# A change to a kernel

A Trainium2 kernel in raw Bass. Each change is traced through the code before it is run; then its result is given, and at the end why.

## The inputs

From the reference program:

~~~python
kernel_name = 'mk_gnn_resnorm_d4_gnn_r8_49c298'
~~~

The reference program's inputs, by name, type and shape:

~~~text
x: float32 [12500, 32]
src: int32 [412500]
dst: int32 [412500]
edge_attr_32: float32 [412500, 32]
edge_weight: float32 [412500]
L1_gnn_eps: float32 [5]
L1_gnn_W1: float32 [5, 32, 32]
L1_gnn_b1: float32 [5, 32]
L1_gnn_W2: float32 [5, 32, 32]
L1_gnn_b2: float32 [5, 32]
L2_gnn_weight: float32 [32, 32]
L3_gnn_w_src: float32 [32]
L3_gnn_w_tgt: float32 [32]
L3_gnn_gate_bias: float32 [1]
~~~

## The kernel

This version passes the check below. Parts that the changes do not touch are left out, as marked.

~~~python
from contextlib import ExitStack
import concourse.bass as bass
from concourse import mybir
F32 = mybir.dt.float32
BF16 = mybir.dt.bfloat16
F8 = mybir.dt.float8e4
I32 = mybir.dt.int32
ALU = mybir.AluOpType
ACT = mybir.ActivationFunctionType
X = mybir.AxisListType.X
P = 128
D = 32
G = 62
EC = P * G
HB = 98
NP = HB * P
BG = 14
BPC = HB // BG
# ... lines 19 to 21 left out
REC = D + 1
WIN = 256
YA = D + 1
BANK = 512
# ... lines 26 to 34 left out
        self.turn, self.slot = turn, slot
        self.number = 2 * turn + slot
class Block:
    layout = (BPC, BG)
    def __init__(self, turn, place):
# ... lines 40 to 42 left out
        self.number = self.per_turn * turn + place
# ... lines 44 to 46 left out
        self.slot = place % 2
        self.h0 = self.n * self.b
        self.n = min(self.n, HB - self.h0)
        self.hs = slice(self.h0, self.h0 + self.n)
# ... lines 51 to 56 left out
def build_program(nc, x, src, dst, edge_attr, edge_weight, eps, w1, b1, w2, b2, w_lin, w_src, w_tgt,
# ... lines 58 to 63 left out
    BLOCKS = NCH * BPC
# ... lines 65 to 74 left out
    slot_dram = [nc.dram_tensor(f"slot_table{c}", (ROWS + EC, REC), F32, kind="Internal").ap() for c in range(NCH)]
    row_dram = nc.dram_tensor("row_table", (NCH, 2, HB, P), BF16, kind="Internal").ap()
    near_dram = nc.dram_tensor("source_marks", (NCH, P, HB * P // 2), BF16, kind="Internal").ap()
    far_dram = nc.dram_tensor("target_marks", (NCH, BPC, P, BG * P), BF16, kind="Internal").ap()
# ... lines 79 to 83 left out
    z_dram = nc.dram_tensor("sum_table", (NT, REC), F32, kind="Internal").ap()
    with ExitStack() as ctx:
# ... lines 86 to 89 left out
        banks = ctx.enter_context(nc.psum_tensor("banks", [P, 8, BANK], F32))
# ... lines 91 to 95 left out
        iota_d = sb("iota_d", [P, WIN, 2], BF16)
        iota_r = sb("iota_r", [P, P, 2], BF16)
        zeros = sb("zeros", [P, BG * REC // 2])
# ... lines 99 to 107 left out
        recs = sb("recs", [P, 2, G, REC], F32, early)
# ... lines 109 to 117 left out
        earlier = sb("earlier", [P, G, P], BF16, sort)
# ... lines 119 to 140 left out
        before = sb("before", [P, 2, 31, HB, 2], BF16, sort)
# ... lines 142 to 146 left out
        rec_in = sb("rec_in", [P, BPC, BG, REC], F32, mid)
# ... lines 148 to 153 left out
        left = sb("left", [P, 2, BG, D], F32, mid)
# ... lines 155 to 160 left out
        far_now = sb("far_now", [P, 2, BG * P], BF16, late)
# ... lines 162 to 164 left out
        hot_td = sb("hot_td", [P, 2, 2, BG * P], BF16, late)
        hot_d3 = sb("hot_d3", [P, 2, BG // 2, WIN, 2], BF16, late)
        hot_s = hot_d3[:, :, :, 0:P, :]
        total3 = sb("total3", [P, 2, BG, D], F32, late)
        left3 = sb("left3", [P, 2, BG, D], F32, late)
        msg_z = sb("msg_z", [P, 2, BG, 3 * D + 1], BF16, late)
        msg3 = msg_z[:, :, :, 0:3 * D]
# ... lines 172 to 176 left out
        deg = sb("deg", [P, HB], F32, late)
        dis = sb("dis", [P, HB], F32, late)
        late.close()
        class NodeRoom:
            def __init__(self, big, small):
                flat = big[:, :].bitcast(F32)
                self.hs = flat[:, 0:HB * D].rearrange("p (b f) -> p b f", f=D)
# ... lines 184 to 200 left out
        class GeneralRoom:
            def __init__(self, words):
                at = [0]
                def take(n, dt=F32):
                    at[0] += n
                    piece = words[0:TILE, at[0] - n:at[0]]
                    return piece if dt is F32 else piece.bitcast(dt)
                self.ends = take(2 * QUAD, I32).rearrange("p (a j) -> p a j", a=2)
                self.attr = take(QUAD * D).rearrange("p (j f) -> p j f", f=D)
                self.weight = take(QUAD)
                self.got, self.got2 = take(D + 2), take(D + 2)
                self.key, self.dump, self.count, self.logit, self.moved = (take(1), take(1), take(1), take(1),
                                                                           take(1))
                self.target = take(1, I32)
                self.wide, self.same, self.lower = take(TILE), take(TILE), take(TILE)
                self.msg, self.totals = take(REC), take(REC)
        gen = GeneralRoom(agg)
        near8, hot_far = near3[:, :].bitcast(F8), dl_bc[:, :].bitcast(F8).rearrange("p (b k m) -> p b k m", b=BPC, k=2)
        halves = lambda blk: slice(blk.across.start // 2, blk.across.stop // 2)
        room01 = NodeRoom(lo_bc, hot_d)
        room23 = NodeRoom(dl_bc, hot_d3)
        rooms = (room01, room01, room23, room23)
        grid = banks[:, :, :].rearrange("p c n -> p (c n)")[:, 0:HB * D].rearrange("p (b f) -> p b f", f=D)
        def far(bank, first, n):
# ... lines 225 to 230 stand in the diff
        made, numbered, edges_in, x_in, cleared = (sem("made"), sem("numbered"), sem("edges_in"),
                                                   sem("x_in"), sem("cleared"))
        lows_made, lows_turned, base_made, base_spread, digits_made = (
            sem("lows_made"), sem("lows_turned"), sem("base_made"), sem("base_spread"), sem("digits_made"))
        hot_h_made, grouped, group_copied, prefixed, prefix_copied = (
            sem("hot_h_made"), sem("grouped"), sem("group_copied"), sem("prefixed"), sem("prefix_copied"))
        ranked, moved_made, moved_done, lodl_made, rows_turned, rows_copied = (
            sem("ranked"), sem("moved_made"), sem("moved_done"), sem("lodl_made"), sem("rows_turned"),
            sem("rows_copied"))
        rows_out = [sem(f"rows_out{s}") for s in (0, 1)]
        recs_in = [sem(f"recs_in{s}") for s in (0, 1)]
        slots_zeroed = [sem(f"slots_zeroed{s}") for s in (0, 1)]
        scattered = [sem(f"scattered{s}") for s in (0, 1)]
        staged, spent = sem("staged"), sem("spent")
        worst_made, worst_summed, flagged = sem("worst_made"), sem("worst_summed"), sem("flagged")
        hot_t_made = [sem(f"hot_t_made{q}") for q in range(4)]
        hot_d_made = [sem(f"hot_d_made{q}") for q in range(4)]
        gathered = [sem(f"gathered{q}") for q in range(4)]
        taken = [sem(f"taken{q}") for q in range(4)]
        first_made = {q: sem(f"first_made{q}") for q in (1, 2, 3)}
        rest_made = {q: sem(f"rest_made{q}") for q in (1, 2, 3)}
        second_made = {q: sem(f"second_made{q}") for q in (1, 2, 3)}
        msg_made = {q: sem(f"msg_made{q}") for q in (1, 2, 3)}
# ... lines 254 to 256 left out
        far_kept, far_out = sem("far_kept"), [sem(f"far_out{s}") for s in (0, 1)]
        lo_in = [sem(f"lo_in{r}") for r in range(SBPC)]
        rec_back = [sem(f"rec_back{r}") for r in range(BPC)]
        dl_in = [sem(f"dl_in{r}") for r in range(BPC)]
# ... lines 261 to 301 left out
        def sweep(eng):
            with eng.Fori(0, TURNS - 1) as i:
                for place in range(14):
                    yield Block(i, place), 14
            for place in range(14):
                yield Block(TURNS - 1, place), 13 - place
# ... lines 308 to 313 left out
        def straight():
            for n in range(BLOCKS):
                yield Block(n // 14, n % 14), BLOCKS - 1 - n
# ... lines 317 to 327 left out
        def node_view(table, cols):
            return table[0:NP, cols].rearrange("(l h) f -> l h f", h=HB)
# ... lines 330 to 334 left out
        def _(sp):
# ... lines 336 to 347 left out
            def zero_slots(number, zeroed):
                sp.dma_start(slot_dram[number][0:ROWS, :].rearrange(
                    "(p r) q -> p (r q)", p=P).rearrange("p (a w) -> p a w", a=BG),
                    zeros[:, :].unsqueeze(1).to_broadcast([P, BG, BG * REC // 2])
# ... lines 352 to 406 left out
            def load_params(layer):
                room = rooms[layer]
                if layer == 1:
# ... lines 410 to 416 left out
                    sp.dma_start(room.b2_all, b2[last_layer:last_layer + 1, :].to_broadcast([P, D])
                                 ).then_inc(params_in[1], 16)
                    sp.dma_start(room.scale, row(eps)[:, last_layer:last_layer + 1].to_broadcast([P, 1])
                                 ).then_inc(params_in[1], 16)
                if layer == 2:
# ... lines 422 to 425 left out
                    sp.dma_start(room.vec_src, row(w_src).to_broadcast([P, D])).then_inc(params_in[2], 16)
                    sp.dma_start(room.vec_tgt, row(w_tgt).to_broadcast([P, D])).then_inc(params_in[2], 16)
                    sp.dma_start(room.bias, row(gate_bias).to_broadcast([P, 1])).then_inc(params_in[2], 16)
# ... lines 429 to 435 left out
            def load_dl(blk):
                sp.dma_start(dl_bc[:, blk.across],
                             row_dram[bass.ds(blk.chunk, 1), 1, blk.h0:blk.h0 + BG, :]
                             .rearrange("c h r -> c (h r)").to_broadcast([P, BG * P])
# ... lines 440 to 447 left out
            def store_far(blk):
                wait_alone(sp, far_kept, 2 * blk.number + 6)
                sp.dma_start(far_dram[bass.ds(blk.chunk, 1), blk.b, :, :].rearrange("c p s -> (c p) s"),
                             far_now[:, blk.slot, :]).then_inc(far_out[blk.slot], 16)
# ... lines 452 to 462 left out
            def fast():
# ... lines 464 to 470 left out
                for k in range(BPC):
                    load_dl(first.ahead(k))
                for blk, more in sweep(sp):
                    if blk.b == 1 and more >= BPC - 1:
                        sp.wait_ge(taken[2], blk.number)
                        load_chunk(0, blk.chunk + 1, 1 - blk.par)
                    if more >= BPC:
                        sp.wait_ge(hot_t_made[2], 2 * blk.number + 2)
                        load_dl(blk.ahead(BPC))
# ... lines 480 to 489 left out
                for k in range(BPC):
                    load_near(first.ahead(k))
                    load_far(first.ahead(k))
                for blk, more in sweep(sp):
                    if blk.b == 1 and more >= BPC - 1:
                        sp.wait_ge(taken[3], blk.number)
                        load_chunk(1, blk.chunk + 1, 1 - blk.par)
                    if more >= BPC:
                        wait_alone(sp, gathered[3], blk.number + 3)
                        load_near(blk.ahead(BPC))
                        load_far(blk.ahead(BPC))
# ... lines 501 to 514 left out
            def general():
                for layer in range(4):
                    sp.dma_start(z_dram.rearrange("(p a) q -> p a q", p=P),
                                 zeros[:, 0:REC].unsqueeze(1).to_broadcast([P, NT // P, REC])).then_inc(z_zeroed, 16)
                    load_tiles(layer)
                    sp.wait_ge(tiles_done, layer + 1)
                    sp.dma_start(rooms[layer].hs, node_view(z_dram, slice(0, D))).then_inc(z_back, 16)
                    if layer == 2:
                        with nc.allow_non_contiguous_dma(reason="one word per node"):
                            sp.dma_start(deg[:, :].unsqueeze(2), node_view(z_dram, slice(D, D + 1))
# ... lines 525 to 531 left out
                    if layer == 2:
                        sp.dma_start(node_view(y_dram, slice(0, D)), room23.hs).then_inc(stored[2], 16)
                        with nc.allow_non_contiguous_dma(reason="one word per node"):
                            sp.dma_start(node_view(y_dram, slice(D, D + 1)), room23.a.unsqueeze(2)
                                         ).then_inc(stored[2], 16)
                            sp.dma_start(node_view(y_dram, slice(D + 1, D + 2)), room23.b.unsqueeze(2)
# ... lines 538 to 542 left out
        def _(pool):
# ... lines 544 to 554 left out
            for tile, pattern, base, mult in (
                    (part_col[:, 0:1], [[0, 1]], 0, 1), (part_col[:, 1:2], [[0, 1]], 1, 1),
                    (part_col[:, 2:3], [[0, 1]], 1 + P, 1), (iota_h[:, :, :], [[1, HB], [0, 2]], 0, 0),
                    (iota_r[:, :, :], [[1, P], [0, 2]], 0, 0), (iota_d[:, :, :], [[1, WIN], [0, 2]], 1, 0), (edge_no[:, :], [[1, G]], 0, G)):
                pool.iota(tile, pattern=pattern, base=base, channel_multiplier=mult,
                          allow_small_or_imprecise_dtypes=True).then_inc(numbered, 1)
            def scatter_chunk(c, loads):
                pool.wait_ge(ranked, c.number + 1)
                pool.wait_ge(recs_in[c.slot], 16 * (len(SPANS) + 1) * c.turn + 16 * loads)
                if c.turn == 0:
                    pool.wait_ge(slots_zeroed[c.slot], 16)
                else:
                    pool.wait_ge(slots_zeroed[0], tables_zeroed((c.number - 2) // BATCH))
                pool.tensor_copy(idx_now[:, c.slot, :], idx[:, c.number, :]).then_inc(staged, 1)
                pool.tensor_copy(recs[:, c.slot, :, D], w_now[:, c.slot, :]).then_inc(staged, 1)
                pool.wait_ge(staged, 2 * c.number + 2)
                for g in range(G):
                    pool.indirect_dma_start(
                        out=slot_dram[c.number], out_offset=bass.IndirectOffsetOnAxis(ap=idx_now[:, c.slot, g:g + 1], axis=0),
                        in_=recs[:, c.slot, g, :], in_offset=None).then_inc(scattered[c.slot], 16)
                    if g % RUN == RUN - 1:
                        pool.wait_ge(scattered[c.slot], 16 * (G * c.turn + g + 1))
                    if g + 1 in (16, 32, 48):
                        pool.sem_inc(spent, 1)
            for number in range(NCH):
                scatter_chunk(Chunk(number // 2, number % 2), 4 if number == NCH - 1 else len(SPANS) + 1)
            for slot in (0, 1):
                pool.wait_ge(scattered[slot], 16 * G * TURNS)
            def sum_targets():
                for blk, more in straight():
                    left, second = left3[:, blk.slot], msg_z[:, blk.slot, :, D + 1:2 * D + 1]
                    pool.wait_ge(rest_made[2], blk.number + 1)
                    pool.tensor_copy(second, left).then_inc(second_made[2], 1)
                    pool.wait_ge(second_made[2], blk.number + 1)
                    pool.tensor_tensor(msg_z[:, blk.slot, :, 2 * D + 1:3 * D + 1], left, second, ALU.subtract
                                       ).then_inc(msg_made[2], 1)
            def sum_gated():
                for blk, more in straight():
                    pool.wait_ge(second_made[3], blk.number + 1)
                    pool.tensor_tensor(msg3[:, blk.slot, :, 2 * D:3 * D], left3[:, blk.slot],
                                       msg3[:, blk.slot, :, D:2 * D], ALU.subtract).then_inc(msg_made[3], 1)
            def fast():
                sum_targets()
                sum_gated()
            def general():
                pool.affine_select(out=gen.lower, in_=ones[0:TILE, 0:TILE], compare_op=ALU.is_gt, fill=0.0,
                                   base=0, pattern=[[-1, TILE]], channel_multiplier=1).then_inc(gen_ready, 1)
                pool.iota(gen.dump, pattern=[[0, 1]], base=NP, channel_multiplier=1,
                          allow_small_or_imprecise_dtypes=True).then_inc(gen_ready, 1)
                for layer in range(4):
                    table = general_tables[layer]
                    cols = table.shape[1]
                    half, past = layer // 2, 16 * QUADS * (layer % 2)
                    if layer:
                        pool.wait_ge(stored[layer - 1], 48 if layer == 3 else 16)
                    pool.wait_ge(z_zeroed, 16 * (layer + 1))
                    with pool.Fori(0, QUADS) as t:
                        wait_alone(pool, ends_in[layer], 32 * t + 32)
                        for j in range(QUAD):
                            near = 1 if layer == 2 else 0
                            pool.indirect_dma_start(
                                out=gen.got[:, 0:cols], out_offset=None, in_=table,
                                in_offset=bass.IndirectOffsetOnAxis(ap=gen.ends[:, near, j:j + 1], axis=0)
                            ).then_inc(rows_got[half][j], 16)
                            if layer == 3:
                                pool.indirect_dma_start(
                                    out=gen.got2[:, 0:cols], out_offset=None, in_=table,
# ... lines 622 to 631 left out
        across = lambda v: v.unsqueeze(2).to_broadcast([P, HB, D])
        along = lambda v: v.unsqueeze(1).to_broadcast([P, HB, D])
        @block.vector
        def _(dve):
# ... lines 636 to 662 left out
            v.scalar_tensor_tensor(out=lo[:, :, :], in0=digit[:, :, :], scalar=1.0, in1=under[:, :, :], op0=ALU.add,
                                   op1=ALU.subtract)
# ... lines 665 to 671 left out
            v.tensor_tensor(spread[:, :], base_col[:, 1:2], base_col[:, 0:1], ALU.subtract)
# ... lines 673 to 678 left out
            v.scalar_tensor_tensor(out=dl[:, :, :], in0=dst_n[:, :, :], scalar=1.0,
                                   in1=base_all[:, :].unsqueeze(2).to_broadcast([P, NCH, G]),
                                   op0=ALU.add, op1=ALU.subtract)
            dve.drain()
            v.tensor_copy(banks[:, 7, 0:HB], words_of(iota_h))
            v.tensor_copy(banks[:, 7, HB:HB + P], words_of(iota_r))
# ... lines 685 to 688 left out
            by_h = lambda t: t.unsqueeze(2).to_broadcast([P, 31, HB, 2])
            def make_hot_h(c):
                v.tensor_tensor(hot_h[:, c.slot], by_h(pairs(hi, c)),
                                far_h.unsqueeze(1).to_broadcast([P, 31, HB, 2]), ALU.is_equal
                                ).then_inc(hot_h_made, 1)
            def rank_chunk(c):
# ... lines 695 to 723 left out
                v.tensor_tensor(hot_r[:, :, :, :], rank_bf[:, :, :].unsqueeze(2).to_broadcast([P, 31, P, 2]),
                                far_r.unsqueeze(1).to_broadcast([P, 31, P, 2]), ALU.is_equal)
# ... lines 726 to 737 left out
            v.tensor_scalar(flag[:, 0:1], banks[0:1, 7, BANK - 1:BANK], 1.0, None, ALU.min)
            dve.drain().then_inc(flagged, 1)
            def split(parts_of, rest):
                for q in range(3):
                    v.tensor_copy(parts_of(q), rest)
                    dve.drain()
                    if q < 2:
                        v.tensor_tensor(rest, rest, parts_of(q), ALU.subtract)
                        dve.drain()
            def nodes(layer, sums, fast):
                room = rooms[layer]
                if layer == 1:
# ... lines 750 to 757 left out
                    v.scalar_tensor_tensor(out=room.hs, in0=xs[:, :, :], scalar=room.scale, in1=sums,
                                           op0=ALU.mult, op1=ALU.add)
                    dve.drain().then_inc(inner_made[1], 1)
                    for g, blocks in enumerate(groups):
                        dve.wait_ge(projected[1], g + 1)
                        n = len(blocks)
                        v.tensor_tensor(room.hs[:, blocks[0]:blocks[0] + n, :],
                                        room.b2_all.unsqueeze(1).to_broadcast([P, n, D]),
# ... lines 766 to 768 left out
                    v.scalar_tensor_tensor(out=xs[:, :, :], in0=room.hs, scalar=0.0, in1=xs[:, :, :],
                                           op0=ALU.max, op1=ALU.add)
                if layer == 2:
                    v.memset(room.wt, 0.0).then_inc(params_cleared[2], 1)
                    v.tensor_scalar(stat[:, :], deg[:, :], 1.0, None, ALU.min)
                    v.tensor_scalar(dis[:, :], deg[:, :], 1.0, None, ALU.max)
# ... lines 775 to 785 left out
                if layer == 3:
                    if fast:
                        dve.wait_ge(turned[3], 1)
                    v.tensor_tensor(room.hs, across(dis[:, :]), sums, ALU.mult)
                    dve.drain()
                    v.tensor_tensor(xs[:, :, :], xs[:, :, :], room.hs, ALU.add)
                if layer == 0:
                    if fast:
                        dve.wait_ge(turned[0], 1)
                    v.tensor_tensor(xs[:, :, :], xs[:, :, :], sums, ALU.add)
# ... lines 796 to 800 left out
                v.tensor_tensor(xs[:, :, :], xs[:, :, :], across(stat[:, :]), ALU.subtract)
# ... lines 802 to 810 left out
                if layer < 2 and fast:
                    v.tensor_copy(room.hs, xs[:, :, :])
# ... lines 813 to 815 left out
                    split(lambda q: parts[:, :, q, :], room.hs)
                if layer == 2:
# ... lines 818 to 823 left out
                    v.tensor_tensor(room.hs, xs[:, :, :], across(dis[:, :]), ALU.mult)
# ... lines 825 to 829 left out
                    if fast:
# ... lines 831 to 834 left out
                        split(lambda q: parts3[:, :, q, 0:D], room.hs)
# ... lines 836 to 838 left out
            def make_hot_d(q, blk, hot):
# ... lines 840 to 843 left out
                steps = iota_d[:, :, :] if q == 3 else far_d
                v.tensor_tensor(hot[:, blk.slot, 0:half], ids.unsqueeze(2).to_broadcast([P, half, WIN, 2]),
                                steps.unsqueeze(1).to_broadcast([P, half, WIN, 2]), ALU.is_equal
                                ).then_inc(hot_d_made[q], 1)
            def make_hot_t(q, blk):
# ... lines 849 to 852 left out
                v.tensor_scalar(hot_t[:, blk.slot, 0:blk.n * P], lo_bc[:, blk.across], part_col[:, 1:2], None,
                                ALU.is_equal).then_inc(hot_t_made[q], 1)
            def make_hot_td(q, blk):
                dve.wait_ge(dl_in[blk.b], 16 * blk.chunk + (16 + 16 * NCH * (q - 2)))
                dve.wait_ge(gathered[q], blk.number + 1)
                dve.wait_ge(far_kept, 2 * blk.number + 2)
                for k in (0, 1):
                    v.tensor_scalar(hot_td[:, blk.slot, k, :], dl_bc[:, blk.across], part_col[:, 1 + k:2 + k], None,
                                    ALU.is_equal).then_inc(hot_t_made[q], 1)
# ... lines 862 to 870 left out
            def sum_sources():
                start_sweep(0)
                v.tensor_copy(banks[:, 5, 0:WIN], words_of(iota_d))
# ... lines 874 to 877 left out
                for blk, more in source_sweep(dve):
                    if more >= 2:
# ... lines 880 to 885 left out
            def sum_edges():
                start_sweep(1)
                v.tensor_copy(banks[:, 5, 0:WIN], words_of(iota_d))
# ... lines 889 to 894 left out
                first = Block(0, 0)
                make_hot_t(1, first)
                make_hot_t(1, first.ahead(1))
                take(first)
                for blk, more in sweep(dve):
                    if more >= 1:
                        take(blk.ahead(1))
                    dve.wait_ge(first_made[1], blk.number + 1)
                    part = lambda q: msg[:, blk.slot, :, q * D:(q + 1) * D]
                    v.scalar_tensor_tensor(out=left[:, blk.slot], in0=total[:, blk.slot], scalar=0.0, in1=part(0),
                                           op0=ALU.max, op1=ALU.subtract).then_inc(rest_made[1], 1)
                    if more >= 2:
                        make_hot_t(1, blk.ahead(2))
                    make_hot_d(1, blk, hot_d)
                    if blk.b == 1:
                        add_sums(1, agg, blk.chunk, 1 - blk.par, blk.number + 1)
                    dve.wait_ge(second_made[1], blk.number + 1)
                    v.tensor_tensor(part(2), left[:, blk.slot], part(1), ALU.subtract).then_inc(msg_made[1], 1)
                add_sums(1, agg, NCH, 1, BLOCKS + 2)
                dve.drain().then_inc(added[1], 1)
            def sum_targets():
# ... lines 916 to 924 stand in the diff
                take(first)
                make_hot_td(2, first.ahead(2))
                for blk, more in sweep(dve):
                    if more >= 1:
                        take(blk.ahead(1))
                    dve.wait_ge(first_made[2], blk.number + 1)
                    v.tensor_tensor(left3[:, blk.slot], total3[:, blk.slot], msg_z[:, blk.slot, :, 0:D], ALU.subtract
                                    ).then_inc(rest_made[2], 1)
                    if more >= 3:
                        make_hot_td(2, blk.ahead(3))
# ... lines 935 to 949 stand in the diff
                                    "p c g -> p (c g)"), 0.5, None, ALU.is_ge).then_inc(hot_d_made[2], 1)
            def sum_gated():
                start_sweep(3)
                def found(blk):
                    return banks[:, blk.slot, 0:BG * 36].rearrange("p (g f) -> p g f", f=36)
                def make_logits(blk):
                    dve.wait_ge(gathered[3], blk.number + 3)
                    v.tensor_reduce(logit[:, blk.slot, :], found(blk)[:, :, D:36], X, ALU.add
                                    ).then_inc(logits_made, 1)
                def take(blk):
                    dve.wait_ge(gated, blk.number + 1)
                    v.tensor_tensor(total3[:, blk.slot], found(blk)[:, :, 0:D],
                                    gate[:, blk.slot, :].unsqueeze(2).to_broadcast([P, BG, D]), ALU.mult
                                    ).then_inc(taken[3], 1)
                first = Block(0, 0)
                make_logits(first)
                take(first)
                make_logits(first.ahead(1))
                for blk, more in sweep(dve):
                    if more >= 1:
                        take(blk.ahead(1))
                    dve.wait_ge(first_made[3], blk.number + 1)
                    part = lambda q: msg3[:, blk.slot, :, q * D:(q + 1) * D]
                    v.tensor_tensor(left3[:, blk.slot], total3[:, blk.slot], part(0), ALU.subtract
                                    ).then_inc(rest_made[3], 1)
                    if more >= 2:
# ... lines 976 to 979 left out
                    dve.wait_ge(rest_made[3], blk.number + 1)
                add_sums(3, agg3, NCH, 1, BLOCKS + 2)
                dve.drain().then_inc(added[3], 1)
            def fast():
# ... lines 984 to 987 left out
                v.tensor_copy(room01.hs, xs[:, :, :])
                v.memset(agg[:, :], 0.0)
                dve.drain()
                split(lambda q: parts[:, :, q, :], room01.hs)
# ... lines 992 to 996 left out
                sum_targets()
                nodes(2, rooms[2].hs, True)
                sum_gated()
                nodes(3, grid, True)
            def general():
# ... lines 1002 to 1008 left out
                for layer in range(4):
                    half, past = layer // 2, 16 * QUADS * (layer % 2)
                    key = 0 if layer == 2 else 1
                    with dve.Fori(0, QUADS) as t:
                        for j in range(QUAD):
# ... lines 1014 to 1023 left out
                            v.tensor_scalar(gen.same, banks[0:TILE, 0, 0:TILE], gen.key, None, ALU.is_equal)
                            dve.drain()
                            v.tensor_tensor(gen.wide, gen.same, gen.lower, ALU.mult)
                            v.tensor_tensor(gen.moved, gen.dump, gen.key, ALU.subtract)
# ... lines 1028 to 1051 left out
                            v.tensor_copy(gen.totals, banks[0:TILE, 1, 0:REC])
# ... lines 1053 to 1055 left out
                    nodes(layer, rooms[layer].hs, False)
            fast_or_general(dve, fast, general)
        @block.scalar
        def _(act):
# ... lines 1060 to 1067 left out
            act.sem_inc(far_kept, 4)
            def copy_prefixes(c):
                act.wait_ge(grouped, c.number + 1)
                s.copy(in_group[:, :], banks[:, 0, 0:HB]).then_inc(group_copied, 1)
                act.wait_ge(before_used, c.number + 1)
                for k in range(FILLS):
                    n = 2 if k < FILLS - 1 else 1
                    act.wait_ge(prefixed, FILLS * c.number + k + 1)
                    s.copy(before[:, c.slot, 2 * k:2 * k + n, :, :].rearrange("p a h t -> p a t h"),
                           banks[:, 1 + k % 4, 0:2 * n * HB].rearrange("p (a t h) -> p a t h", t=2, h=HB)
                           ).then_inc(prefix_copied, 1)
            def copy_moved(c):
                act.wait_ge(moved_done, c.number + 2)
                s.copy(lodl[:, bass.ds(c.number, 1), :].rearrange("p c h -> p (c h)"), banks[:, 5, 0:2 * HB]
# ... lines 1082 to 1084 left out
                s.copy(rows_now[:, c.slot, :], banks[0:HB, 6, 0:2 * P]).then_inc(rows_copied, 1)
# ... lines 1086 to 1100 left out
            def nodes(layer):
                room = rooms[layer]
                def copy_rows(g):
# ... lines 1104 to 1107 left out
                    s.copy(room.inner[0:m, g % 2, :], banks[0:m, g % 2, 0:P]).then_inc(inner_copied[layer], 1)
# ... lines 1109 to 1125 left out
            def load_lo(blk):
                act.dma_start(lo_bc[:, blk.across],
                              row_dram[bass.ds(blk.chunk, 1), 0, blk.hs, :]
                              .rearrange("c h r -> c (h r)").to_broadcast([P, blk.n * P])
# ... lines 1130 to 1135 left out
            def sum_sources():
# ... lines 1137 to 1139 left out
                for blk, more in source_sweep(act):
                    act.wait_ge(gathered[0], blk.number + 3)
                    act.wait_ge(summed[0], blk.number + 1)
                    for j, n in ((0, 5), (1, blk.n - 5)):
                        s.copy(msg[:, blk.slot, 5 * j:5 * j + n, :].rearrange("p g f -> p (g f)"),
                               banks[:, 2 * blk.slot + j, 0:3 * D * n]).then_inc(taken[0], 1)
                    if more >= SBPC:
                        load_lo(blk.ahead(SBPC))
            def sum_edges():
# ... lines 1149 to 1152 left out
                def keep_weight(blk):
                    if blk.b == 0:
                        act.wait_ge(w_out[blk.par], 16 * blk.turn + 16)
                    s.copy(w_col[:, blk.par, blk.h0:blk.h0 + BG], rec_in[:, blk.b, :, D]).then_inc(w_copied, 1)
                    act.wait_ge(w_copied, blk.number + 1)
                    if blk.b == BPC - 1:
# ... lines 1159 to 1165 left out
                def keep_near(blk):
# ... lines 1167 to 1169 left out
                    s.copy(near_now[:, :].bitcast(F8), hot_t[:, blk.slot, :], saturate=False).then_inc(near_kept, 1)
# ... lines 1171 to 1174 left out
                for k in range(BPC):
                    load(first.ahead(k))
                keep_near(first)
                make_first(first)
                keep_near(first.ahead(1))
                for blk, more in straight():
                    act.wait_ge(rest_made[1], blk.number + 1)
                    s.copy(msg[:, blk.slot, :, D:2 * D], left[:, blk.slot]).then_inc(second_made[1], 1)
                    if more >= 1:
                        make_first(blk.ahead(1))
                    keep_weight(blk)
                    if more >= BPC:
                        load(blk.ahead(BPC))
                    if more >= 2:
                        keep_near(blk.ahead(2))
                act.wait_ge(near_out, 16 * BLOCKS)
                for slot in (0, 1):
                    act.wait_ge(w_out[slot], 16 * (TURNS + 1))
            def sum_targets():
                def make_first(blk):
                    act.wait_ge(taken[2], blk.number + 1)
                    act.wait_ge(summed[2], blk.number + 1)
                    s.copy(msg_z[:, blk.slot, :, 0:D], total3[:, blk.slot]).then_inc(first_made[2], 1)
                def keep_far(blk):
# ... lines 1199 to 1207 stand in the diff
                keep_far(first.ahead(1))
                for blk, more in sweep(act):
                    if more >= 1:
                        make_first(blk.ahead(1))
                    if more >= 2:
                        keep_far(blk.ahead(2))
                for slot in (0, 1):
                    act.wait_ge(far_out[slot], 16 + 16 * (BLOCKS // 2))
            def sum_gated():
                def make_gate(blk):
                    act.wait_ge(logits_made, blk.number + 1)
                    s.activation(gate[:, blk.slot, :], logit[:, blk.slot, :], ACT.Sigmoid).then_inc(gated, 1)
                def make_first(blk):
                    act.wait_ge(taken[3], blk.number + 1)
                    act.wait_ge(summed[3], blk.number + 1)
                    s.copy(msg3[:, blk.slot, :, 0:D], total3[:, blk.slot]).then_inc(first_made[3], 1)
                first = Block(0, 0)
                make_gate(first)
                make_first(first)
                make_gate(first.ahead(1))
                for blk, more in sweep(act):
                    act.wait_ge(rest_made[3], blk.number + 1)
                    s.copy(msg3[:, blk.slot, :, D:2 * D], left3[:, blk.slot]).then_inc(second_made[3], 1)
                    if more >= 1:
                        make_first(blk.ahead(1))
                    if more >= 2:
                        make_gate(blk.ahead(2))
            def fast():
# ... lines 1236 to 1242 left out
                sum_targets()
# ... lines 1244 to 1256 left out
        def _(pe):
# ... lines 1258 to 1270 left out
            def count_before(c):
                pe.wait_ge(hot_h_made, c.number + 1)
                for g in range(G):
                    mm = t.matmul(banks[:, 0, 0:HB], band[:, P - 1 - g:2 * P - 1 - g], group_of(hot_h[:, c.slot], g),
                                  start=(g == 0), stop=(g == G - 1))
                mm.then_inc(grouped, 1)
                for k in range(FILLS):
# ... lines 1278 to 1280 left out
                    for j in range(4 if k < FILLS - 1 else 2):
                        g = 4 * k + j
                        sums = banks[:, 1 + k % 4, j * HB:(j + 1) * HB]
                        t.matmul(sums, below[:, :], group_of(hot_h[:, c.slot], g), start=True, stop=False)
                        mm = t.matmul(sums, earlier[:, g, :], in_group[:, :], start=False, stop=True)
                    mm.then_inc(prefixed, 1)
            def move(c):
                pe.wait_ge(moved_made, c.number + 1)
                for g in range(G):
                    mm = t.matmul(banks[:, 5, 0:2 * HB].rearrange("p (q h) -> p q h", q=2), group_of(hot_r, g),
                                  moved[:, :, g // 2, :, g % 2], start=(g == 0), stop=(g == G - 1))
                mm.then_inc(moved_done, 1)
                pe.wait_ge(lodl_made, c.number + 1)
                pe.wait_ge(rows_copied, c.number + 1)
                for q in (0, 1):
                    mm = t.matmul(banks[0:HB, 6, q * P:(q + 1) * P],
                                  lodl[:, bass.ds(c.number, 1), q * HB:(q + 1) * HB].rearrange("p c h -> p (c h)"),
                                  ident_bf[:, :], start=True, stop=True)
                mm.then_inc(rows_turned, 1)
# ... lines 1300 to 1305 left out
            t.matmul(banks[0:1, 7, BANK - 1:BANK], worst[:, 0:1], ones[:, 0:1], start=True, stop=False)
            t.matmul(banks[0:1, 7, BANK - 1:BANK], spread[:, 0:1], ones[0:NCH, 0:1], start=False, stop=True
                     ).then_inc(worst_summed, 1)
            def turn_sums(q, table):
                pe.wait_ge(added[q], NCH + 3)
                by_block = table[:, 0:NP].rearrange("k (l h) -> k h l", h=HB)
                for h in range(HB):
                    mm = t.matmul(grid[:, h, :], by_block[:, h, :], stack[:, :], start=True, stop=True)
                mm.then_inc(turned[q], 1)
            def nodes(layer):
                room = rooms[layer]
# ... lines 1317 to 1324 left out
                def turn(g):
                    blocks = groups[g]
                    t.transpose(banks[0:len(blocks) * D, g % 2, 0:P],
                                room.hs[:, blocks[0]:blocks[-1] + 1, :].rearrange("p b f -> p (b f)"),
# ... lines 1329 to 1354 left out
            null = zeros[:, :].bitcast(BF16)
            def start_sums(q):
                t.matmul(banks[0:3 * D, 7, 0:WIN], null[0:1, 0:3 * D], null[0:1, 0:WIN], start=True, stop=True
                         ).then_inc(summed[q], 2)
            def slots_of(blk, g):
                return slice(g * P, (g + 1) * P)
            def kept_of(blk, g):
                return slice((blk.h0 + g) * P, (blk.h0 + g + 1) * P)
            def sum_block(q, blk, rows, hot):
# ... lines 1364 to 1366 left out
                for g in range(blk.n):
                    mm = t.matmul(banks[0:3 * D, 6 + blk.par, 0:WIN], rows[:, blk.slot, g, :],
                                  hot[:, blk.slot, g // 2, :, g % 2], start=(blk.b == 0 and g == 0),
                                  stop=(blk.b == blk.per_chunk - 1 and g == blk.n - 1))
                mm.then_inc(summed[q], 1)
            def sum_sources():
                def gather(blk):
                    pe.wait_ge(hot_t_made[0], blk.number + 1)
                    for g in range(blk.n):
                        mm = t.matmul(banks[:, 2 * blk.slot + g // 5, 3 * D * (g % 5):3 * D * (g % 5 + 1)],
                                      hot_t[:, blk.slot, slots_of(blk, g)],
                                      parts[:, blk.h0 + g, :, :].rearrange("p q f -> p (q f)"), start=True, stop=True)
                    mm.then_inc(gathered[0], 1)
                first = SourceBlock(0, 0)
                gather(first)
                gather(first.ahead(1))
                for blk, more in source_sweep(pe):
                    pe.wait_ge(taken[0], 2 * blk.number + 2)
                    if more >= 2:
                        gather(blk.ahead(2))
                    sum_block(0, blk, msg, hot_d)
            def sum_edges():
                def gather(blk):
                    pe.wait_ge(hot_t_made[1], blk.number + 1)
                    for g in range(BG):
                        for q in range(3):
                            mm = t.matmul(banks[:, blk.slot, D * g:D * g + D], hot_t[:, blk.slot, slots_of(blk, g)],
                                          parts[:, blk.h0 + g, q, :], start=(q == 0), stop=(q == 2))
                    mm.then_inc(gathered[1], 1)
                first = Block(0, 0)
                gather(first)
                gather(first.ahead(1))
                for blk, more in sweep(pe):
                    if more >= 2:
                        pe.wait_ge(taken[1], blk.number + 1)
                        gather(blk.ahead(2))
# ... lines 1403 to 1410 stand in the diff
                    pe.wait_ge(hot_t_made[2], 2 * blk.number + 2)
                    pe.wait_ge(chunk_in[0][blk.par], 32 * blk.turn + 32)
# ... lines 1413 to 1419 stand in the diff
                def scatter(blk):
# ... lines 1421 to 1429 stand in the diff
                first = Block(0, 0)
                gather(first)
                pe.wait_ge(taken[2], 1)
                gather(first.ahead(1))
                for blk, more in sweep(pe):
                    if more >= 2:
                        pe.wait_ge(taken[2], blk.number + 2)
                        gather(blk.ahead(2))
                    scatter(blk)
            def sum_gated():
                def gather(blk):
                    pe.wait_ge(lo_in[blk.b], 16 * blk.chunk + (16 + 32 * NCH))
                    pe.wait_ge(chunk_in[1][blk.par], 16 * blk.turn + 16)
                    wait_alone(pe, dl_in[blk.b], 16 * blk.chunk + (16 + 16 * NCH))
                    for g in range(BG):
                        at = 36 * g
                        for q in range(3):
                            t.matmul(banks[:, blk.slot, at:at + YA], near8[:, kept_of(blk, g)],
                                     parts3[:, blk.h0 + g, q, :], start=(q == 0), stop=(q == 2))
                        for k in (0, 1):
                            mm = t.matmul(banks[:, blk.slot, at + YA:at + 36], hot_far[:, blk.b, k, slots_of(blk, g)],
                                          b_win[:, blk.par, k, 0:3], start=(k == 0), stop=(k == 1))
                    mm.then_inc(gathered[3], 1)
                first = Block(0, 0)
                gather(first)
                gather(first.ahead(1))
                pe.wait_ge(taken[3], 1)
                gather(first.ahead(2))
                for blk, more in sweep(pe):
                    if more >= 3:
                        pe.wait_ge(taken[3], blk.number + 2)
                        gather(blk.ahead(3))
                    pe.wait_ge(msg_made[3], blk.number + 1)
                    sum_block(3, blk, msg3, hot_d3)
            def fast():
                pe.wait_ge(parts_made, 1)
                start_sums(0)
                sum_sources()
                turn_sums(0, agg)
                pe.wait_ge(ready[0], 1)
                start_sums(1)
                sum_edges()
                turn_sums(1, agg)
                nodes(1)
                pe.wait_ge(ready[1], 1)
                sum_targets()
                nodes(2)
                pe.wait_ge(ready[2], 1)
                start_sums(3)
                sum_gated()
                turn_sums(3, agg3)
            def general():
                for layer in range(4):
                    with pe.Fori(0, TILES) as i:
# ... lines 1484 to 1488 left out
                        t.matmul(banks[0:TILE, 1, 0:REC], gen.same, gen.msg, start=True, stop=True
# ... lines 1490 to 1510 left out
~~~

## The check

Each version is built for the chip and then run in the instruction-level simulator with its race detector on. The run must end, and the outputs must be finite and agree with the reference within bounds. A version can fail by a data race, a semaphore race, a deadlock, NaN or inf, wrong values, a read of memory that it has not written, or a refusal by the build. The simulator fills memory that was never written with NaN and refuses most reads of bytes that still belong to an earlier tile.

## Change 1, to the kernel above

~~~diff
--- before.py
+++ after.py
@@ -225,6 +225,7 @@
             return banks[:, bank, first:first + n].bitcast(BF16).rearrange("p (h t) -> p h t", t=2)
         words_of = lambda tile: tile[:, :, :].rearrange("p h t -> p (h t)").bitcast(F32)
         far_d = far(5, 0, WIN)
+        far_s = banks[:, 6:8, :].rearrange("p c n -> p (c n)")[:, BANK - P // 2:BANK + P // 2]
         far_h, far_r = far(7, 0, HB), far(7, HB, P)
         far_lo, far_dl = far(7, HB + P, G // 2), far(7, HB + P + G // 2, G // 2)
         groups = [range(h, min(h + 4, HB)) for h in range(0, HB, 4)]
@@ -916,9 +917,11 @@
                 def take(blk):
                     dve.wait_ge(gathered[2], blk.number + 3)
                     dve.wait_ge(chunk_in[0][blk.par], 32 * blk.turn + 32)
-                    v.tensor_tensor(total3[:, blk.slot], banks[:, 7, 0:BG * D].rearrange("p (g f) -> p g f", f=D),
+                    v.tensor_tensor(total3[:, blk.slot], banks[:, 7, P // 2:P // 2 + BG * D].rearrange("p (g f) -> p g f", f=D),
                                     w_chunk[:, blk.par, blk.h0:blk.h0 + BG].unsqueeze(2).to_broadcast([P, BG, D]),
                                     ALU.mult).then_inc(taken[2], 1)
+                v.tensor_copy(far_s, words_of(iota_d)[:, 0:P])
+                dve.drain()
                 first = Block(0, 0)
                 make_hot_td(2, first)
                 make_hot_td(2, first.ahead(1))
@@ -935,15 +938,22 @@
                     make_hot_s(blk)
                     dve.wait_ge(rest_made[2], blk.number + 1)
                 dve.wait_ge(summed[2], BLOCKS + 2)
-                z = banks[:, 0:BPC, 0:BG * REC].rearrange("p c (g f) -> p c g f", f=REC)
-                v.tensor_copy(rooms[2].hs.rearrange("p (c g) f -> p c g f", g=BG), z[:, :, :, 0:D])
-                v.tensor_copy(deg[:, :].rearrange("p (c g) -> p c g", g=BG), z[:, :, :, D])
+                z = banks[:, :, 0:(BG + 1) * REC].rearrange("p c (g f) -> p c g f", f=REC)
+                cut = BG * (BPC - 1)
+                sums = rooms[2].hs
+                v.tensor_copy(sums[:, 0:cut, :].rearrange("p (c g) f -> p c g f", g=BG), z[:, 0:BPC - 1, 0:BG, 0:D])
+                v.tensor_copy(sums[:, cut:HB - 1, :], z[:, BPC - 1, 0:BG - 1, 0:D])
+                v.tensor_copy(sums[:, HB - 1, :], z[:, 0, BG, 0:D])
+                v.tensor_copy(deg[:, 0:cut].rearrange("p (c g) -> p c g", g=BG), z[:, 0:BPC - 1, 0:BG, D])
+                v.tensor_copy(deg[:, cut:HB - 1], z[:, BPC - 1, 0:BG - 1, D])
+                v.tensor_copy(deg[:, HB - 1:HB], z[:, 0, BG, D:REC])
                 dve.drain()
             def make_hot_s(blk):
                 dve.wait_ge(summed[2], blk.number + 1)
                 ids = lodl[:, bass.ds(blk.chunk, 1), blk.h0:blk.h0 + BG].rearrange("p c (a t) -> p (c a) t", t=2)
+                steps = far_s.bitcast(BF16).rearrange("p (h t) -> p h t", t=2)
                 v.tensor_tensor(hot_s[:, blk.slot], ids.unsqueeze(2).to_broadcast([P, BG // 2, P, 2]),
-                                iota_d[:, 0:P, :].unsqueeze(1).to_broadcast([P, BG // 2, P, 2]), ALU.is_equal
+                                steps.unsqueeze(1).to_broadcast([P, BG // 2, P, 2]), ALU.is_equal
                                 ).then_inc(hot_d_made[2], 1)
                 v.tensor_scalar(msg_z[:, blk.slot, :, D],
                                 lodl[:, bass.ds(blk.chunk, 1), HB + blk.h0:HB + blk.h0 + BG].rearrange(
@@ -1199,9 +1209,8 @@
                     act.wait_ge(hot_t_made[2], 2 * blk.number + 2)
                     act.wait_ge(far_out[blk.slot], 16 * blk.per_chunk * blk.turn + 16 * (blk.place // 2) + 16)
                     act.sem_inc(passed, 1)
-                    for k in (0, 1):
-                        s.copy(far_now[:, blk.slot, k * (BG * P // 2):(k + 1) * (BG * P // 2)].bitcast(F8),
-                               hot_td[:, blk.slot, k, :], saturate=False).then_inc(far_kept, 1)
+                    s.copy(far_now[:, blk.slot, :].bitcast(F8), hot_td[:, blk.slot].rearrange("p k m -> p (k m)"),
+                           saturate=False).then_inc(far_kept, 2)
                 first = Block(0, 0)
                 keep_far(first)
                 make_first(first)
@@ -1403,8 +1412,11 @@
                     pe.wait_ge(msg_made[1], blk.number + 1)
                     sum_block(1, blk, msg, hot_d)
             def sum_targets():
+                t.matmul(banks[:, 0, BG * REC:(BG + 1) * REC], null[0:1, 0:P], null[0:1, 0:REC], start=True, stop=False,
+                         skip_group_check=True)
                 for c in range(BPC):
-                    mm = t.matmul(banks[:, c, 0:BG * REC], null[0:1, 0:P], null[0:1, 0:BG * REC], start=True,
+                    cols = REC * (BG - 1 if c == BPC - 1 else BG)
+                    mm = t.matmul(banks[:, c, 0:cols], null[0:1, 0:P], null[0:1, 0:cols], start=True,
                                   stop=False, skip_group_check=True)
                 mm.then_inc(summed[2], 2)
                 def gather(blk):
@@ -1413,7 +1425,7 @@
                     for g in range(BG):
                         for k in (0, 1):
                             for q in range(3):
-                                mm = t.matmul(banks[:, 7, D * g:D * g + D], hot_td[:, blk.slot, k, slots_of(blk, g)],
+                                mm = t.matmul(banks[:, 7, P // 2 + D * g:P // 2 + D * g + D], hot_td[:, blk.slot, k, slots_of(blk, g)],
                                               x_win[:, blk.par, k, q * D:(q + 1) * D], start=(k == 0 and q == 0),
                                               stop=(k == 1 and q == 2))
                     mm.then_inc(gathered[2], 1)
@@ -1421,9 +1433,9 @@
                     pe.wait_ge(hot_d_made[2], 2 * blk.number + 2)
                     pe.wait_ge(msg_made[2], blk.number + 1)
                     for g in range(BG):
-                        at = REC * g
+                        bank, at = (0, REC * BG) if (blk.b, g) == (BPC - 1, BG - 1) else (blk.b, REC * g)
                         for first, end, cols in ((0, D + 1, D + 1), (D + 1, 2 * D + 1, D), (2 * D + 1, 3 * D + 1, D)):
-                            mm = t.matmul(banks[:, blk.b, at:at + cols], hot_s[:, blk.slot, g // 2, :, g % 2],
+                            mm = t.matmul(banks[:, bank, at:at + cols], hot_s[:, blk.slot, g // 2, :, g % 2],
                                           msg_z[:, blk.slot, g, first:end], start=False, stop=False,
                                           skip_group_check=True)
                     mm.then_inc(summed[2], 1)
~~~

### Trace

1. The hunks in order.
   - `far_s` is new: flat words 448..575 of banks 6 and 7, that is bank 6 words 448..511 and bank 7 words 0..63.
   - DVE `take` in `sum_targets` reads bank 7 at 64..511 instead of 0..447. A `tensor_copy` into `far_s` and a drain are added before the first block.
   - The final DVE copy-out splits into six copies; node block 97 comes from bank 0, words 462..494.
   - `make_hot_s` takes its steps from `far_s` instead of SBUF `iota_d`.
   - ACT `keep_far` becomes one copy with `then_inc(far_kept, 2)`.
   - PE zeroes bank 0 words 462..494, and bank 6 only to word 429. `gather` writes bank 7 at 64..511. `scatter` sends (b=6, g=13) to bank 0.

2. Do the words overlap? BPC = 98/14 = 7 and REC = 33. Bank 6 sums hold 13*33 = 429 words, and `far_s` starts at 448. Bank 7 sums run from 64 to 64+448 = 512, and `far_s` ends at 64. Bank 0 holds 462 words plus 33, ending at 495. By byte address everything is disjoint and inside its bank.

3. Are the constants and operands right? `words_of(iota_d)` has 256 fp32 words of paired bf16, and `[:, 0:P]` gives steps 1..128, the same as `iota_d[:, 0:P, :]`. The write to PSUM is fp32, a 4-byte dtype, as the PSUM page asks. The bf16 view of 128 words is 256 elements, rearranged to [P, 128, 2]. The compare has one PSUM input, the other being SBUF `lodl`, so the limit of one PSUM tensor input is kept. The `far_s` write is followed by `dve.drain()` before any reader on DVE.

4. Does the second zeroing matmul lose the extra group's state? The first writes bank 0 words 462..494 with `start=True`; the c=0 one then clears the bits of the whole bank. The data there stays zero with clear bits. The first scatter to (6, 13) has `cols` = D+1 = 33, which covers all 33 words, overwrites and sets the bits; the two 32-column matmuls then add. Overwriting zero equals adding to it. Bank 6 and the other banks keep set bits over their zeros. Later gathers with `start=True` in bank 7 clear bits only, so the data of `far_s` survives.

5. Copy-out: cut = 84. Blocks 0..83 come from banks 0..5; 84..96 are 13 blocks of bank 6; 97 is `z[:, 0, BG, ...]`, words 462..494. `deg[:, 97:98]` receives `D:REC`, one word. All shapes match, and the wait `summed[2] >= BLOCKS + 2` covers the last scatter: 2 + BLOCKS.

6. `keep_far`: `hot_td[:, slot]` is [P, 2, 1792], flattened to 3584; `far_now[:, slot, :]` as F8 is also 3584. The order k=0, then k=1, is kept. `far_kept` starts at 4 and reaches 2n+6 after block n, which is what `store_far` awaits. `make_hot_td(n)` waits 2n+2, so block n-2 is copied. One increment of 2 skips an odd value that no printed wait uses.

7. Can DVE read `far_s` while PE writes bank 7? Semaphore values: `take(k)` waits `gathered[2] >= k+3`, so gather k brings it to k+3. In iteration n, PE waits `taken[2] >= n+2`, given by DVE's `take(n+1)` at the head of the same iteration, and then runs `gather(n+2)` into bank 7, words 64..511. Its `hot_t_made` need, 2(n+2)+2, was met by `make_hot_td(n+2)` in iteration n-1.
   DVE meanwhile does `left3`, `make_hot_td(n+3)` and `make_hot_s(n)`. `make_hot_td(n+3)` waits `gathered[2] >= n+4`, which is gather n+1, already past. `make_hot_s(n)` waits `summed[2] >= n+1`; scatter k gives k+3, so this is scatter n-2, also past. Nothing makes `make_hot_s(n)` wait for `gather(n+2)`, nor the reverse.

8. Numbers for n=0: after `take(1)`, `taken` = 2 and PE starts `gather(2)`, which is 14*2*3 = 84 matmuls. DVE runs `make_hot_s(0)` with `summed` >= 1, which the initial 2 satisfies. It reads bank 7 words 0..63 on all 128 partitions. For a middle n=20, `gather(22)` waits `taken` 22, and `make_hot_s(20)` waits only `summed` 21, the value after scatter 18. For the last, n = BLOCKS-1, no gather remains, but scatter of BLOCKS-2 can still run.

9. Bank 6 has the same gap. `scatter(n)` of a block with b=6 writes bank 6 in all quadrants. For n=6, `make_hot_s(7)` waits `summed` 8, which is scatter 5, so it may read bank 6 words 448..511 while scatter 6 writes there. The added `tensor_copy(far_s, ...)` also has no printed wait against PE's zeroing of bank 6; PE passes `ready[1]` and goes. Who raises `ready[1]`, and where, is in lines left out.

10. Does disjointness of words excuse this? The Trainium skill's PSUM page says a TensorE write and a VectorE read in one bank and quadrant at once raise a collision even at disjoint columns, and asks that guards go by bank and quadrant. Before the change `make_hot_s` read `iota_d` in SBUF, and bank 7 was read by DVE only in `take`, fenced by `gathered` and `taken`. The older `far_d` sits in bank 5, which the source and edge sweeps do not write in the printed matmuls. So this exposure is new.

11. Weighing: arithmetic, accumulation bits, shapes and counts hold. The unordered same-bank accesses of PE and DVE recur each block from the first iteration, and are met before any output is compared. The remaining doubt is whether the detector judges by bank or by bytes; by bytes the version would be clean. The forecast is a PSUM bank conflict between `gather` or `scatter` and `make_hot_s`.

Verdict before the run: it fails with a data race (chance of passing: 36 in 100).

### Result

The version failed with a data race.

~~~text
PsumBankConflict: PSUM bank conflict (core 0): DVE WRITE(banks) and the earlier PE WRITE(banks) both use PSUM bank 6, partitions 0-31, and nothing orders them: the earlier instruction is PE instruction #43864 and engine DVE is only synchronized with PE instructions through #43856.
Prior Instruction I-29170 :  PE Matmult out=[dt.float32@banks_set+3072:[[4096, 128], [1, 429]]] in=[dt.bfloat16@zeros_set:[[462, 1], [1, 429]], dt.bfloat16@zeros_set:[[462, 1], [1, 128]]] start_tensor_calc=True stop_tensor_calc=False tile_size=(32, 128) tile_position=(0, 0)  update:S[summed2]+=2
Current Instruction I-15932 : DVE TensorCopy out=[dt.float32@banks_set+3520:[[4096, 128], [1, 128]]] in=[dt.float32@iota_d_set:[[256, 128], [1, 128]]] 
~~~

## Trying a fix

Step 9 found it: PE's 429-column zeroing matmul (`summed2` += 2) and DVE's 128-word `far_s` copy share bank 6 unordered. Steps 7 to 9 name the siblings, `make_hot_s` against `gather` and `scatter`. A repair that leaves these accesses in banks 6 and 7 must order all three pairs by bank.

~~~diff
--- before.py
+++ after.py
@@ -921,4 +921,5 @@
                                     w_chunk[:, blk.par, blk.h0:blk.h0 + BG].unsqueeze(2).to_broadcast([P, BG, D]),
                                     ALU.mult).then_inc(taken[2], 1)
+                dve.wait_ge(summed[2], 2)
                 v.tensor_copy(far_s, words_of(iota_d)[:, 0:P])
                 dve.drain()
@@ -950,5 +951,5 @@
                 dve.drain()
             def make_hot_s(blk):
-                dve.wait_ge(summed[2], blk.number + 1)
+                dve.wait_ge(summed[2], blk.number + (2 if blk.b == 0 else 1))
                 ids = lodl[:, bass.ds(blk.chunk, 1), blk.h0:blk.h0 + BG].rearrange("p c (a t) -> p (c a) t", t=2)
                 steps = far_s.bitcast(BF16).rearrange("p (h t) -> p h t", t=2)
@@ -1447,4 +1448,5 @@
                     if more >= 2:
                         pe.wait_ge(taken[2], blk.number + 2)
+                        pe.wait_ge(hot_d_made[2], 2 * blk.number + 2)
                         gather(blk.ahead(2))
                     scatter(blk)
~~~

The copy follows zeroing and precedes `gather(0)`. `gather(n+2)` now follows `make_hot_s(n)`, and `take(n+2)` already holds `make_hot_s(n+1)` behind it. After a `b == 6` block, the next `make_hot_s` awaits count n+2, scatter n-1; scatter n already awaits `make_hot_s(n)`. No cycle shows: of DVE's work, scatter n-1 needs only that of earlier iterations. The risk is that left-out lines raise `ready[1]` late or touch these banks, but this looks small. Chance of passing: 87 in 100.

The patched version passed the check.

The pass confirms that the waits order every same-bank pair the check met, without deadlock; it was not run on a chip. The patch cures the fault and keeps `far_s` in PSUM. Among what is given up is the overlap of `gather(n+2)` with `make_hot_s(n)` and, at `b == 0`, of scatter n-1 with `make_hot_s(n)`. The PE wait also counts the `msg_z` column, where `2 * blk.number + 1` would cover the PSUM read. No wait was tested alone.

## Why change 1 failed

Disjoint words in one bank do not excuse two engines from being ordered. The rule comes from the message and agrees with the Trainium skill's PSUM page: guard by bank and quadrant, not by address. The added `dve.drain()` orders DVE alone.

Before the change, `make_hot_s` took its steps from SBUF. In this sweep DVE met bank 7 only in `take`, fenced by `gathered` and `taken`, and the sum banks only after `dve.wait_ge(summed[2], BLOCKS + 2)`.

A chip would be harmed if the two writes overlapped in time: the page reports PSUM_COLLISION even at disjoint columns (this write pair on one host only), with the VectorE write mostly dropped, which would damage the step table. Not run.

The trace in hindsight. The forecast of a failure by a data race was right, and step 9 decided it with the copy that "has no printed wait against PE's zeroing of bank 6".

Step 11 is false in naming the conflict as one "between `gather` or `scatter` and `make_hot_s`": the reported pair is the copy before the loop and the zeroing. Step 10 is false in "bank 7 was read by DVE only in `take`": the `flag` line reads `banks[0:1, 7, BANK - 1:BANK]` too, outside this sweep.

Step 11's doubt, bank or bytes, is settled: bank. Step 9 left open where `ready[1]` is raised. The `make_hot_s` pairs of steps 7 to 9 recount correctly, but no run reported them; the patched version orders them together with the first pair.

To carry over. When a change parks a constant in spare words of a PSUM bank, check that its initial write, as well as every later read, is ordered against each access by another engine to that bank and quadrant, the zeroing matmuls included.
